# Pair-interaction tower: embedding high/low split moved after a single transpose, low weight halves moved to GpSimd, three left-product slots, one Z bank, and most of the first top layer overlapped with the interaction loop

A Trainium2 kernel in raw Bass, reviewed for correctness before it was run.

## The reference

~~~python
import numpy as np
import jax
import jax.numpy as jnp
def _softmax(x, axis=-1):
    return jax.nn.softmax(x, axis=axis)
def _gelu(x):
    return jax.nn.gelu(x, approximate=True)
def _silu(x):
    return jax.nn.silu(x)
def _sigmoid(x):
    return jax.nn.sigmoid(x)
def _layernorm(x, axis=-1, eps=1e-05):
    m = jnp.mean(x, axis=axis, keepdims=True)
    v = jnp.var(x, axis=axis, keepdims=True)
    return (x - m) / jnp.sqrt(v + eps)
def _scatter_add(tgt, idx, src, axis=0):
    return tgt.at[idx].add(src)
def _segment_sum(src, seg, n):
    return jax.ops.segment_sum(src, seg, n)
kernel_name = 'mk_dlrm_tower_d1_rec_r8_9b0e6f'
def setup_inputs(seed: int=0):
    np.random.seed(seed)
    _w = jnp.asarray
    def _rec_inputs():
        import jax
        import jax.numpy as jnp
        _tk = jax.random.key(seed)
        dense_ctx = jax.random.normal(jax.random.fold_in(_tk, 190), (512, 16), jnp.float32)
        ids = jnp.stack([jax.random.randint(jax.random.fold_in(_tk, 200 + f), (512,), 0, v, jnp.int32) for f, v in enumerate([1000, 1000, 125000, 12500, 12500, 125000, 1250, 12500, 125000, 1000, 1000, 1250, 1000, 12500, 1250, 1000, 1250, 12500, 1000, 1000, 1000, 12500, 1000, 1250, 12500, 1250, 1000, 12500, 1000, 1000, 1250, 1250])], axis=1)
        tbl_0 = 0.05 * jax.random.normal(jax.random.fold_in(_tk, 500 + 0), (1000, 64), jnp.float32)
        tbl_1 = 0.05 * jax.random.normal(jax.random.fold_in(_tk, 500 + 1), (1000, 64), jnp.float32)
        tbl_2 = 0.05 * jax.random.normal(jax.random.fold_in(_tk, 500 + 2), (125000, 64), jnp.float32)
        tbl_3 = 0.05 * jax.random.normal(jax.random.fold_in(_tk, 500 + 3), (12500, 64), jnp.float32)
        tbl_4 = 0.05 * jax.random.normal(jax.random.fold_in(_tk, 500 + 4), (12500, 64), jnp.float32)
        tbl_5 = 0.05 * jax.random.normal(jax.random.fold_in(_tk, 500 + 5), (125000, 64), jnp.float32)
        tbl_6 = 0.05 * jax.random.normal(jax.random.fold_in(_tk, 500 + 6), (1250, 64), jnp.float32)
        tbl_7 = 0.05 * jax.random.normal(jax.random.fold_in(_tk, 500 + 7), (12500, 64), jnp.float32)
        tbl_8 = 0.05 * jax.random.normal(jax.random.fold_in(_tk, 500 + 8), (125000, 64), jnp.float32)
        tbl_9 = 0.05 * jax.random.normal(jax.random.fold_in(_tk, 500 + 9), (1000, 64), jnp.float32)
        tbl_10 = 0.05 * jax.random.normal(jax.random.fold_in(_tk, 500 + 10), (1000, 64), jnp.float32)
        tbl_11 = 0.05 * jax.random.normal(jax.random.fold_in(_tk, 500 + 11), (1250, 64), jnp.float32)
        tbl_12 = 0.05 * jax.random.normal(jax.random.fold_in(_tk, 500 + 12), (1000, 64), jnp.float32)
        tbl_13 = 0.05 * jax.random.normal(jax.random.fold_in(_tk, 500 + 13), (12500, 64), jnp.float32)
        tbl_14 = 0.05 * jax.random.normal(jax.random.fold_in(_tk, 500 + 14), (1250, 64), jnp.float32)
        tbl_15 = 0.05 * jax.random.normal(jax.random.fold_in(_tk, 500 + 15), (1000, 64), jnp.float32)
        tbl_16 = 0.05 * jax.random.normal(jax.random.fold_in(_tk, 500 + 16), (1250, 64), jnp.float32)
        tbl_17 = 0.05 * jax.random.normal(jax.random.fold_in(_tk, 500 + 17), (12500, 64), jnp.float32)
        tbl_18 = 0.05 * jax.random.normal(jax.random.fold_in(_tk, 500 + 18), (1000, 64), jnp.float32)
        tbl_19 = 0.05 * jax.random.normal(jax.random.fold_in(_tk, 500 + 19), (1000, 64), jnp.float32)
        tbl_20 = 0.05 * jax.random.normal(jax.random.fold_in(_tk, 500 + 20), (1000, 64), jnp.float32)
        tbl_21 = 0.05 * jax.random.normal(jax.random.fold_in(_tk, 500 + 21), (12500, 64), jnp.float32)
        tbl_22 = 0.05 * jax.random.normal(jax.random.fold_in(_tk, 500 + 22), (1000, 64), jnp.float32)
        tbl_23 = 0.05 * jax.random.normal(jax.random.fold_in(_tk, 500 + 23), (1250, 64), jnp.float32)
        tbl_24 = 0.05 * jax.random.normal(jax.random.fold_in(_tk, 500 + 24), (12500, 64), jnp.float32)
        tbl_25 = 0.05 * jax.random.normal(jax.random.fold_in(_tk, 500 + 25), (1250, 64), jnp.float32)
        tbl_26 = 0.05 * jax.random.normal(jax.random.fold_in(_tk, 500 + 26), (1000, 64), jnp.float32)
        tbl_27 = 0.05 * jax.random.normal(jax.random.fold_in(_tk, 500 + 27), (12500, 64), jnp.float32)
        tbl_28 = 0.05 * jax.random.normal(jax.random.fold_in(_tk, 500 + 28), (1000, 64), jnp.float32)
        tbl_29 = 0.05 * jax.random.normal(jax.random.fold_in(_tk, 500 + 29), (1000, 64), jnp.float32)
        tbl_30 = 0.05 * jax.random.normal(jax.random.fold_in(_tk, 500 + 30), (1250, 64), jnp.float32)
        tbl_31 = 0.05 * jax.random.normal(jax.random.fold_in(_tk, 500 + 31), (1250, 64), jnp.float32)
        _rk = jax.random.fold_in(_tk, 7)
        W_top1 = 0.0441942 * jax.random.normal(jax.random.fold_in(_tk, 801), (512, 512), jnp.float32)
        W_top2 = 0.0441942 * jax.random.normal(jax.random.fold_in(_tk, 802), (512, 256), jnp.float32)
        W_top3 = 0.0625 * jax.random.normal(jax.random.fold_in(_tk, 803), (256, 1), jnp.float32)
        b_top1 = jnp.zeros((512,), jnp.float32)
        b_top2 = jnp.zeros((256,), jnp.float32)
        return (dense_ctx, ids, tbl_0, tbl_1, tbl_2, tbl_3, tbl_4, tbl_5, tbl_6, tbl_7, tbl_8, tbl_9, tbl_10, tbl_11, tbl_12, tbl_13, tbl_14, tbl_15, tbl_16, tbl_17, tbl_18, tbl_19, tbl_20, tbl_21, tbl_22, tbl_23, tbl_24, tbl_25, tbl_26, tbl_27, tbl_28, tbl_29, tbl_30, tbl_31, W_top1, b_top1, W_top2, b_top2, W_top3)
    dense_ctx, ids, tbl_0, tbl_1, tbl_2, tbl_3, tbl_4, tbl_5, tbl_6, tbl_7, tbl_8, tbl_9, tbl_10, tbl_11, tbl_12, tbl_13, tbl_14, tbl_15, tbl_16, tbl_17, tbl_18, tbl_19, tbl_20, tbl_21, tbl_22, tbl_23, tbl_24, tbl_25, tbl_26, tbl_27, tbl_28, tbl_29, tbl_30, tbl_31, W_top1, b_top1, W_top2, b_top2, W_top3 = _rec_inputs()
    def _L0_rec_setup():
        import jax, jax.numpy as jnp
        import numpy as np
        key = jax.random.key(seed)
        k1, k2 = jax.random.split(key)
        B, F, D = (512, 32, 64)
        P = F * (F - 1) // 2
        x = jax.random.normal(k1, (B, F, D), dtype=jnp.float32)
        W = jax.random.normal(k2, (P, D, D), dtype=jnp.float32) * (1.0 / np.sqrt(D))
        return {'x': x, 'W': W}
    _L0_rec_all = _L0_rec_setup()
    _L0_rec_in = {k: v for k, v in _L0_rec_all.items() if k in ('W',)}
    del _L0_rec_all
    return {'dense_ctx': dense_ctx, 'ids': ids, 'tbl_0': tbl_0, 'tbl_1': tbl_1, 'tbl_2': tbl_2, 'tbl_3': tbl_3, 'tbl_4': tbl_4, 'tbl_5': tbl_5, 'tbl_6': tbl_6, 'tbl_7': tbl_7, 'tbl_8': tbl_8, 'tbl_9': tbl_9, 'tbl_10': tbl_10, 'tbl_11': tbl_11, 'tbl_12': tbl_12, 'tbl_13': tbl_13, 'tbl_14': tbl_14, 'tbl_15': tbl_15, 'tbl_16': tbl_16, 'tbl_17': tbl_17, 'tbl_18': tbl_18, 'tbl_19': tbl_19, 'tbl_20': tbl_20, 'tbl_21': tbl_21, 'tbl_22': tbl_22, 'tbl_23': tbl_23, 'tbl_24': tbl_24, 'tbl_25': tbl_25, 'tbl_26': tbl_26, 'tbl_27': tbl_27, 'tbl_28': tbl_28, 'tbl_29': tbl_29, 'tbl_30': tbl_30, 'tbl_31': tbl_31, 'W_top1': W_top1, 'b_top1': b_top1, 'W_top2': W_top2, 'b_top2': b_top2, 'W_top3': W_top3, 'L0_rec_W': _L0_rec_in['W']}
def reference(dense_ctx, ids, tbl_0, tbl_1, tbl_2, tbl_3, tbl_4, tbl_5, tbl_6, tbl_7, tbl_8, tbl_9, tbl_10, tbl_11, tbl_12, tbl_13, tbl_14, tbl_15, tbl_16, tbl_17, tbl_18, tbl_19, tbl_20, tbl_21, tbl_22, tbl_23, tbl_24, tbl_25, tbl_26, tbl_27, tbl_28, tbl_29, tbl_30, tbl_31, W_top1, b_top1, W_top2, b_top2, W_top3, L0_rec_W):
    import jax
    import jax.numpy as jnp
    def _L0_rec_ref(x, W):
        import jax, jax.numpy as jnp
        import numpy as np
        F = x.shape[1]
        idx_i, idx_j = np.triu_indices(F, k=1)
        xi = x[:, idx_i, :]
        xj = x[:, idx_j, :]
        left = jnp.einsum('bpd,pde->bpe', xi, W)
        out = jnp.sum(left * xj, axis=-1)
        return out
    e = jnp.stack([tbl_0[ids[:, 0]], tbl_1[ids[:, 1]], tbl_2[ids[:, 2]], tbl_3[ids[:, 3]], tbl_4[ids[:, 4]], tbl_5[ids[:, 5]], tbl_6[ids[:, 6]], tbl_7[ids[:, 7]], tbl_8[ids[:, 8]], tbl_9[ids[:, 9]], tbl_10[ids[:, 10]], tbl_11[ids[:, 11]], tbl_12[ids[:, 12]], tbl_13[ids[:, 13]], tbl_14[ids[:, 14]], tbl_15[ids[:, 15]], tbl_16[ids[:, 16]], tbl_17[ids[:, 17]], tbl_18[ids[:, 18]], tbl_19[ids[:, 19]], tbl_20[ids[:, 20]], tbl_21[ids[:, 21]], tbl_22[ids[:, 22]], tbl_23[ids[:, 23]], tbl_24[ids[:, 24]], tbl_25[ids[:, 25]], tbl_26[ids[:, 26]], tbl_27[ids[:, 27]], tbl_28[ids[:, 28]], tbl_29[ids[:, 29]], tbl_30[ids[:, 30]], tbl_31[ids[:, 31]]], axis=1)
    z = _L0_rec_ref(e, L0_rec_W)
    z = z.reshape(z.shape[0], -1)
    h = jnp.concatenate([z, dense_ctx], axis=1)
    h = jnp.maximum(h @ W_top1 + b_top1, 0.0)
    h = jnp.maximum(h @ W_top2 + b_top2, 0.0)
    y = h @ W_top3
    return y
_drawn_inputs = setup_inputs
def setup_inputs(seed=0):
    import zlib
    import numpy as np
    out = dict(_drawn_inputs(seed))
    spreads = {'b_top1': (0.0, 0.1), 'b_top2': (0.0, 0.1)}
    factors = {}
    for name, (base, spread) in spreads.items():
        noise = np.random.default_rng([zlib.crc32(name.encode()), seed]).standard_normal(out[name].shape)
        drawn = base * np.exp(spread * noise) if base else spread * noise
        out[name] = jnp.asarray(drawn.astype(out[name].dtype))
    for name, factor in factors.items():
        out[name] = (out[name] * factor).astype(out[name].dtype)
    return out
~~~

## The kernel before

This version passed the check below.

~~~python
import concourse.bass as bass
from concourse import mybir
from contextlib import ExitStack
FP32 = mybir.dt.float32
FP32R = mybir.dt.float32r
INT32 = mybir.dt.int32
ALU = mybir.AluOpType
ACT = mybir.ActivationFunctionType
BATCH, TABLES, DIM, DENSE = 512, 32, 64, 16
PAIRS = TABLES // 2
HIDDEN1, HIDDEN2 = 512, 256
P = 128
BTILES = BATCH // P
ZTILES = 4
COLGROUPS = 4
UNITS_PER_ZTILE = 64
INTERACTIONS = TABLES * (TABLES - 1) // 2
UNITS = PAIRS * PAIRS
UNIT = 2 * DIM
CHUNK = 8 * UNIT
def weight_row(i, j):
    return i * (2 * TABLES - i - 1) // 2 + (j - i - 1)
def blocks():
    out, unit = [], 0
    for b in range(PAIRS):
        for a in range(b + 1):
            out.append((a, b, unit))
            unit += 1 if a == b else 2
    assert unit == UNITS == ZTILES * UNITS_PER_ZTILE
    return out
def z_place(unit):
    q, v = divmod(unit, UNITS_PER_ZTILE)
    return q, v % COLGROUPS, v // COLGROUPS
def layout():
    import numpy as np
    weights = np.full(UNITS * 2, -1)
    rows = np.zeros((ZTILES, P), np.int64)
    place = np.zeros((DENSE, ZTILES, P), np.float32)
    for a, b, unit in blocks():
        for s in range(1 if a == b else 2):
            q, cg, pos = z_place(unit + s)
            for h in range(2):
                row = 32 * cg + 2 * pos + h
                if a == b and h == 0:
                    rows[q, row] = INTERACTIONS + a
                    place[a, q, row] = 1.0
                else:
                    rows[q, row] = weight_row(2 * a + s, 2 * b + h)
                    weights[2 * (unit + s) + h] = rows[q, row]
    return weights, rows, place.reshape(DENSE, ZTILES * P)
def tower(nc, t, out):
    work = blocks()
    NB = len(work)
    CHUNKS = UNITS * UNIT // CHUNK
    NE, NS, NR, NW, NM = 4, 2, 3, 5, 4
    PARTS = 3
    done_with = [max(k for k, (_, _, unit) in enumerate(work) if unit * UNIT // CHUNK <= c) for c in range(CHUNKS)]
    ends = [k for k, (a, b, unit) in enumerate(work) if unit % UNITS_PER_ZTILE + (1 if a == b else 2) >= UNITS_PER_ZTILE]
    first = [b * (b + 1) // 2 for b in range(PAIRS)]
    after = [first[b] - 1 - (4 if b >= 7 else 0) for b in range(PAIRS)]
    def due(k):
        return [b for b in range(PAIRS) if after[b] == k]
    def chunks_due(k):
        return [c for c in range(CHUNKS) if (done_with[c - NW] if c >= NW else -1) == k]
    with ExitStack() as ctx:
        def sb(name, shape, dt=FP32):
            return ctx.enter_context(nc.sbuf_tensor(name, shape, dt))
        def sem(name):
            return ctx.enter_context(nc.semaphore(name))
        ids = sb("ids", [P, BTILES, TABLES], INT32)
        emb = sb("emb", [P, NE, BTILES, P])
        embS = sb("embS", [P, NS, BTILES * 2, 2, DIM], FP32R)
        embT = sb("embT", [P, PAIRS, BATCH])
        embHL = sb("embHL", [P, TABLES, BATCH], FP32R)
        w = sb("w", [P, NR, CHUNK])
        wH = sb("wH", [P, NW, CHUNK], FP32R)
        wL = sb("wL", [P, NW, CHUNK], FP32R)
        prod = sb("prod", [P, NM, 2, BATCH])
        ident = sb("ident", [P, P])
        sel = sb("sel", [P, 16, 32])
        place = sb("place", [DENSE, ZTILES * P])
        denseT = sb("denseT", [DENSE, BATCH])
        zT = sb("zT", [P, ZTILES, BATCH])
        w1 = sb("w1", [P, ZTILES, HIDDEN1])
        w2 = sb("w2", [P, HIDDEN1 // P, HIDDEN2])
        w3 = sb("w3", [P, HIDDEN2 // P])
        b1 = sb("b1", [P, HIDDEN1 // P])
        b2 = sb("b2", [P, HIDDEN2 // P])
        h1 = embT[:, 0:HIDDEN1 // P, :]
        h2 = embT[:, HIDDEN1 // P:(HIDDEN1 + HIDDEN2) // P, :]
        y = embT[0:1, (HIDDEN1 + HIDDEN2) // P, :]
        ps = ctx.enter_context(nc.psum_tensor("ps", [P, 8, BATCH], FP32))
        LEFT, TR, Z = [0, 2], [4, 5], [6, 7]
        ids_in = sem("ids_in")
        dense_in = sem("dense_in")
        top_in = sem("top_in")
        emb_in = [sem(f"emb_in{n}") for n in range(NE)]
        w_in = [sem(f"w_in{n}") for n in range(NR)]
        ident_set = sem("ident_set")
        sel_set = sem("sel_set")
        wH_ready = sem("wH_ready")
        wL_ready = sem("wL_ready")
        embH_ready = sem("embH_ready")
        embL_ready = sem("embL_ready")
        transposed = sem("transposed")
        embT_ready = sem("embT_ready")
        left_ready = sem("left_ready")
        prod_ready = sem("prod_ready")
        summed = sem("summed")
        zT_ready = sem("zT_ready")
        h1_done = sem("h1_done")
        h1_ready = sem("h1_ready")
        h2_done = sem("h2_done")
        h2_ready = sem("h2_ready")
        y_done = sem("y_done")
        y_ready = sem("y_ready")
        stored = sem("stored")
        block = ctx.enter_context(nc.Block())
        @block.sync
        def _(sp):
            sp.dma_start(ids[:, :, :], t["ids"]).then_inc(ids_in, 16)
            for c in range(CHUNKS):
                if c >= NR:
                    sp.wait_ge(wL_ready, c - NR + 1)
                for s in range(2):
                    sp.dma_start(w[s * DIM:(s + 1) * DIM, c % NR, :],
                                 t["L0_rec_W"][:, c * CHUNK:(c + 1) * CHUNK]).then_inc(w_in[c % NR], 16)
                if c == 0:
                    sp.dma_start(denseT[:, :], t["dense_ctx"]).then_inc(dense_in, 16)
                    sp.dma_start(place[:, :], t["place"]).then_inc(dense_in, 16)
                if c == NW:
                    sp.dma_start(w1[:, :, :], t["W_top1"]).then_inc(top_in, 16)
                    sp.dma_start(w2[:, :, :], t["W_top2"]).then_inc(top_in, 16)
                    sp.dma_start(w3[:, :], t["W_top3"]).then_inc(top_in, 16)
                    sp.dma_start(b1[:, :], t["b_top1"]).then_inc(top_in, 16)
                    sp.dma_start(b2[:, :], t["b_top2"]).then_inc(top_in, 16)
            sp.wait_ge(y_ready, 1)
            sp.dma_start(out, y).then_inc(stored, 16)
            sp.wait_ge(stored, 16)
        @block.gpsimd
        def _(pool):
            nc.gpsimd.memset(ident[:, :], 0.0).then_inc(ident_set, 1)
            pool.wait_ge(ident_set, 1)
            nc.gpsimd.affine_select(out=ident[:, :], in_=ident[:, :], compare_op=ALU.not_equal, fill=1.0, base=0,
                                    pattern=[[-1, P]], channel_multiplier=1).then_inc(ident_set, 1)
            pool.wait_ge(ids_in, 16)
            for b in range(PAIRS):
                if b >= NE:
                    pool.wait_ge(embL_ready, b - NE + 1)
                    pool.wait_ge(transposed, PARTS * (b - NE) + 1)
                for f in (2 * b, 2 * b + 1):
                    for n in range(BTILES):
                        nc.gpsimd.indirect_dma_start(
                            out=emb[:, b % NE, n, (f % 2) * DIM:(f % 2 + 1) * DIM], out_offset=None,
                            in_=t[f"tbl_{f}"],
                            in_offset=bass.IndirectOffsetOnAxis(ap=ids[:, n, f:f + 1], axis=0),
                        ).then_inc(emb_in[b % NE], 16)
        @block.tensor
        def _(pe):
            def transpose_pair(b):
                for p in range(PARTS):
                    x = PARTS * b + p
                    if x >= 2:
                        pe.wait_ge(embT_ready, x - 1)
                    if p == 0:
                        pe.wait_ge(emb_in[b % NE], 16 * 2 * BTILES * (b // NE + 1))
                    if p == 1:
                        pe.wait_ge(embL_ready, b + 1)
                    for n in range(BTILES):
                        if p == 0:
                            src = emb[:, b % NE, n, :]
                        else:
                            src = embS[:, b % NS, 2 * n + p - 1, :, :].rearrange("p h d -> p (h d)").bitcast(FP32)
                        last = nc.tensor.transpose(ps[:, TR[x % 2], n * P:(n + 1) * P], src, ident[:, :])
                    last.then_inc(transposed, 1)
            def left(k):
                a, b, unit = work[k]
                pe.wait_ge(embT_ready, PARTS * (b + 1))
                if k >= 2:
                    pe.wait_ge(prod_ready, k - 1)
                for s in range(1 if a == b else 2):
                    c, at = divmod((unit + s) * UNIT, CHUNK)
                    pe.wait_ge(wL_ready, c + 1)
                    for n, part in enumerate((wH, wL)):
                        last = nc.tensor.matmul(ps[:, LEFT[k % 2] + s, :], part[:, c % NW, at:at + UNIT],
                                                embHL[:, 2 * a + s, :], start=n == 0, stop=n == 1)
                last.then_inc(left_ready, 1)
            opened = set()
            def total(k):
                a, b, unit = work[k]
                pe.wait_ge(prod_ready, k + 1)
                for s in range(1 if a == b else 2):
                    q, cg, pos = z_place(unit + s)
                    if q not in opened:
                        opened.add(q)
                        if q >= 2:
                            pe.wait_ge(zT_ready, q - 1)
                        nc.tensor.matmul(ps[:, Z[q % 2], :], place[:, q * P:(q + 1) * P], denseT[:, :],
                                         start=True, stop=False, skip_group_check=True)
                    r = slice(DIM, P) if a == b else slice(0, P)
                    last = nc.tensor.matmul(ps[32 * cg:32 * cg + 32, Z[q % 2], :], sel[r, pos, :],
                                            prod[r, k % NM, s, :], start=False, stop=pos == 15, skip_group_check=True)
                last.then_inc(summed, 1)
            pe.wait_ge(ident_set, 2)
            pe.wait_ge(sel_set, 3)
            pe.wait_ge(dense_in, 32)
            transpose_pair(0)
            for m in range(0, NB + 2, 2):
                for k in range(m, min(m + 2, NB)):
                    left(k)
                    for b in due(k):
                        transpose_pair(b)
                for k in range(max(m - 2, 0), m):
                    total(k)
            pe.wait_ge(top_in, 80)
            pe.wait_ge(zT_ready, ZTILES)
            for m in range(HIDDEN1 // P):
                for q in range(ZTILES):
                    last = nc.tensor.matmul(ps[:, m, :], w1[:, q, m * P:(m + 1) * P], zT[:, q, :],
                                            start=q == 0, stop=q == ZTILES - 1)
                last.then_inc(h1_done, 1)
            for m in range(HIDDEN2 // P):
                for q in range(HIDDEN1 // P):
                    pe.wait_ge(h1_ready, q + 1)
                    last = nc.tensor.matmul(ps[:, 4 + m, :], w2[:, q, m * P:(m + 1) * P], h1[:, q, :],
                                            start=q == 0, stop=q == HIDDEN1 // P - 1)
                last.then_inc(h2_done, 1)
            for q in range(HIDDEN2 // P):
                pe.wait_ge(h2_ready, q + 1)
                last = nc.tensor.matmul(ps[0:1, 6, :], w3[:, q:q + 1], h2[:, q, :],
                                        start=q == 0, stop=q == HIDDEN2 // P - 1)
            last.then_inc(y_done, 1)
        @block.vector
        def _(dve):
            def weights_lo(c):
                dve.wait_ge(wH_ready, c + 1)
                if c >= NW:
                    dve.wait_ge(left_ready, done_with[c - NW] + 1)
                nc.vector.tensor_tensor(wL[:, c % NW, :], w[:, c % NR, :], wH[:, c % NW, :].bitcast(FP32),
                                        ALU.subtract).then_inc(wL_ready, 1)
            def pair_lo(b):
                dve.wait_ge(embH_ready, b + 1)
                nc.vector.tensor_tensor(embS[:, b % NS, :, 1, :],
                                        emb[:, b % NE, :, :].rearrange("p n (f d) -> p (n f) d", f=2),
                                        embS[:, b % NS, :, 0, :].bitcast(FP32), ALU.subtract).then_inc(embL_ready, 1)
            nc.vector.memset(sel[:, :, :], 0.0).then_inc(sel_set, 1)
            dve.wait_ge(sel_set, 1)
            flat = sel[:, :, :].rearrange("p a c -> p (a c)")
            nc.vector.memset(flat[0:DIM, 0:511:34], 1.0).then_inc(sel_set, 1)
            nc.vector.memset(flat[DIM:P, 1:512:34], 1.0).then_inc(sel_set, 1)
            for c in chunks_due(-1):
                weights_lo(c)
            pair_lo(0)
            for k, (a, b, unit) in enumerate(work):
                dve.wait_ge(left_ready, k + 1)
                if k >= NM:
                    dve.wait_ge(summed, k - NM + 1)
                bank = LEFT[k % 2]
                if a == b:
                    nc.vector.tensor_tensor(prod[DIM:P, k % NM, 0, :], ps[DIM:P, bank, :], embT[DIM:P, b, :],
                                            ALU.mult).then_inc(prod_ready, 1)
                else:
                    nc.vector.tensor_tensor(prod[:, k % NM, :, :], ps[:, bank:bank + 2, :],
                                            embT[:, b:b + 1, :].broadcast_to([P, 2, BATCH]),
                                            ALU.mult).then_inc(prod_ready, 1)
                for n in due(k):
                    pair_lo(n)
                for c in chunks_due(k):
                    weights_lo(c)
            dve.wait_ge(y_done, 1)
            nc.vector.tensor_copy(y, ps[0:1, 6, :]).then_inc(y_ready, 1)
        @block.scalar
        def _(act):
            def weights_hi(c):
                act.wait_ge(w_in[c % NR], 32 * (c // NR + 1))
                if c >= NW:
                    act.wait_ge(left_ready, done_with[c - NW] + 1)
                nc.scalar.copy(wH[:, c % NW, :], w[:, c % NR, :]).then_inc(wH_ready, 1)
            def pair_hi(b):
                act.wait_ge(emb_in[b % NE], 16 * 2 * BTILES * (b // NE + 1))
                if b >= NS:
                    act.wait_ge(transposed, PARTS * (b - NS + 1))
                nc.scalar.copy(embS[:, b % NS, :, 0, :],
                               emb[:, b % NE, :, :].rearrange("p n (f d) -> p (n f) d", f=2)).then_inc(embH_ready, 1)
            def pair_out(b):
                for p in range(PARTS):
                    act.wait_ge(transposed, PARTS * b + p + 1)
                    dst = embT[:, b, :] if p == 0 else embHL[:, 2 * b + p - 1, :]
                    nc.scalar.copy(dst, ps[:, TR[(PARTS * b + p) % 2], :]).then_inc(embT_ready, 1)
            def z_out(q):
                act.wait_ge(summed, ends[q] + 1)
                nc.scalar.copy(zT[:, q, :], ps[:, Z[q % 2], :]).then_inc(zT_ready, 1)
            for c in chunks_due(-1):
                weights_hi(c)
            pair_hi(0)
            pair_out(0)
            for k in range(NB):
                for b in due(k):
                    pair_hi(b)
                    pair_out(b)
                for c in chunks_due(k):
                    weights_hi(c)
                if k - 4 in ends:
                    z_out(ends.index(k - 4))
            z_out(ZTILES - 1)
            act.wait_ge(top_in, 80)
            for m in range(HIDDEN1 // P):
                act.wait_ge(h1_done, m + 1)
                nc.scalar.activation(h1[:, m, :], ps[:, m, :], ACT.Relu, bias=b1[:, m:m + 1]).then_inc(h1_ready, 1)
            for m in range(HIDDEN2 // P):
                act.wait_ge(h2_done, m + 1)
                nc.scalar.activation(h2[:, m, :], ps[:, 4 + m, :], ACT.Relu, bias=b2[:, m:m + 1]).then_inc(h2_ready, 1)
def kernel(**inputs):
    import numpy as np
    import concourse.bacc as bacc
    from concourse.bass_utils import run_bass_kernel_spmd
    def tiled(a):
        a = a.reshape(-1, P, a.shape[-1])
        return a.transpose(1, 0, 2)
    nc = bacc.Bacc("TRN2", target_bir_lowering=False, num_devices=1)
    weights, rows, place = layout()
    x = {name: np.asarray(a) for name, a in inputs.items()}
    arrays = {f"tbl_{f}": x[f"tbl_{f}"] for f in range(TABLES)}
    arrays["ids"] = tiled(x["ids"])
    arrays["dense_ctx"] = x["dense_ctx"].T
    w = np.zeros((DIM, 2 * UNITS, DIM), x["L0_rec_W"].dtype)
    w[:, weights >= 0] = x["L0_rec_W"][weights[weights >= 0]].transpose(1, 0, 2)
    arrays["L0_rec_W"] = w.reshape(DIM, UNITS * UNIT)
    arrays["W_top1"] = tiled(x["W_top1"][rows.reshape(-1)])
    arrays["W_top2"] = tiled(x["W_top2"])
    arrays["W_top3"] = x["W_top3"].reshape(-1, P).T
    arrays["b_top1"] = x["b_top1"].reshape(-1, P).T
    arrays["b_top2"] = x["b_top2"].reshape(-1, P).T
    arrays["place"] = place
    arrays = {name: np.ascontiguousarray(a) for name, a in arrays.items()}
    t = {name: nc.dram_tensor(f"in_{name}", a.shape, mybir.dt.from_np(a.dtype), kind="ExternalInput").ap()
         for name, a in arrays.items()}
    out = nc.dram_tensor("out_y", (1, BATCH), FP32, kind="ExternalOutput").ap()
    tower(nc, t, out)
    r = run_bass_kernel_spmd(nc, [{f"in_{name}": a for name, a in arrays.items()}], core_ids=[0])
    return r.results[0]["out_y"].reshape(BATCH, 1)
~~~

## The change

The change takes work off the critical engines. Each embedding pair is transposed once, and its high and low FP32R halves are cut straight from PSUM by ScalarE and VectorE. GpSimd computes the low weight halves after the first six chunks. The freed PSUM banks give the left products three slots. The block order keeps two-unit blocks on even units, so none straddles a Z tile, and one Z bank serves all four tiles. The first three quarters of the first top layer run inside the interaction loop, into storage reused from `emb`, so only the last quarter remains for the tail.

~~~diff
--- before.py
+++ after.py
@@ -22,9 +22,9 @@
     return i * (2 * TABLES - i - 1) // 2 + (j - i - 1)
 def blocks():
     out, unit = [], 0
     for b in range(PAIRS):
-        for a in range(b + 1):
+        for a in ([b] + list(range(b)) if b % 2 else range(b + 1)):
             out.append((a, b, unit))
             unit += 1 if a == b else 2
     assert unit == UNITS == ZTILES * UNITS_PER_ZTILE
     return out
@@ -51,14 +51,16 @@
 def tower(nc, t, out):
     work = blocks()
     NB = len(work)
     CHUNKS = UNITS * UNIT // CHUNK
-    NE, NS, NR, NW, NM = 4, 2, 3, 5, 4
-    PARTS = 3
+    NE, NR, NW, NL, NM = 4, 3, 6, 3, 4
+    LAG = 4
     done_with = [max(k for k, (_, _, unit) in enumerate(work) if unit * UNIT // CHUNK <= c) for c in range(CHUNKS)]
-    ends = [k for k, (a, b, unit) in enumerate(work) if unit % UNITS_PER_ZTILE + (1 if a == b else 2) >= UNITS_PER_ZTILE]
-    first = [b * (b + 1) // 2 for b in range(PAIRS)]
-    after = [first[b] - 1 - (4 if b >= 7 else 0) for b in range(PAIRS)]
+    ends = [k for k, (a, b, unit) in enumerate(work) if (unit + (1 if a == b else 2)) % UNITS_PER_ZTILE == 0]
+    after = [b * (b + 1) // 2 - 1 - (4 if b >= 7 else 0) for b in range(PAIRS)]
+    DVE_CHUNKS = NW
+    split_after = [min(PAIRS - 1, work[done_with[c - NW]][1] + 2) if c >= DVE_CHUNKS else None for c in range(CHUNKS)]
+    early = [ends[ZTILES - 2] + LAG + 6 + 4 * m for m in range(HIDDEN1 // P)]
     def due(k):
         return [b for b in range(PAIRS) if after[b] == k]
     def chunks_due(k):
         return [c for c in range(CHUNKS) if (done_with[c - NW] if c >= NW else -1) == k]
@@ -68,9 +70,8 @@
         def sem(name):
             return ctx.enter_context(nc.semaphore(name))
         ids = sb("ids", [P, BTILES, TABLES], INT32)
         emb = sb("emb", [P, NE, BTILES, P])
-        embS = sb("embS", [P, NS, BTILES * 2, 2, DIM], FP32R)
         embT = sb("embT", [P, PAIRS, BATCH])
         embHL = sb("embHL", [P, TABLES, BATCH], FP32R)
         w = sb("w", [P, NR, CHUNK])
         wH = sb("wH", [P, NW, CHUNK], FP32R)
@@ -88,41 +89,50 @@
         b2 = sb("b2", [P, HIDDEN2 // P])
         h1 = embT[:, 0:HIDDEN1 // P, :]
         h2 = embT[:, HIDDEN1 // P:(HIDDEN1 + HIDDEN2) // P, :]
         y = embT[0:1, (HIDDEN1 + HIDDEN2) // P, :]
+        h1_part = emb[:, :, :, :].rearrange("p s n c -> p s (n c)")
         ps = ctx.enter_context(nc.psum_tensor("ps", [P, 8, BATCH], FP32))
-        LEFT, TR, Z = [0, 2], [4, 5], [6, 7]
+        LEFT, TR, Z = [0, 2, 4], 6, 7
         ids_in = sem("ids_in")
         dense_in = sem("dense_in")
         top_in = sem("top_in")
         emb_in = [sem(f"emb_in{n}") for n in range(NE)]
         w_in = [sem(f"w_in{n}") for n in range(NR)]
         ident_set = sem("ident_set")
         sel_set = sem("sel_set")
         wH_ready = sem("wH_ready")
-        wL_ready = sem("wL_ready")
-        embH_ready = sem("embH_ready")
-        embL_ready = sem("embL_ready")
+        wL_dve = sem("wL_dve")
+        wL_pool = sem("wL_pool")
         transposed = sem("transposed")
         embT_ready = sem("embT_ready")
+        embLo_ready = sem("embLo_ready")
         left_ready = sem("left_ready")
         prod_ready = sem("prod_ready")
         summed = sem("summed")
         zT_ready = sem("zT_ready")
+        part_done = sem("part_done")
+        part_ready = sem("part_ready")
         h1_done = sem("h1_done")
+        h1_added = sem("h1_added")
         h1_ready = sem("h1_ready")
         h2_done = sem("h2_done")
         h2_ready = sem("h2_ready")
         y_done = sem("y_done")
         y_ready = sem("y_ready")
         stored = sem("stored")
         block = ctx.enter_context(nc.Block())
+        def wait_split(eng, c):
+            if c < DVE_CHUNKS:
+                eng.wait_ge(wL_dve, c + 1)
+            else:
+                eng.wait_ge(wL_pool, c - DVE_CHUNKS + 1)
         @block.sync
         def _(sp):
             sp.dma_start(ids[:, :, :], t["ids"]).then_inc(ids_in, 16)
             for c in range(CHUNKS):
                 if c >= NR:
-                    sp.wait_ge(wL_ready, c - NR + 1)
+                    wait_split(sp, c - NR)
                 for s in range(2):
                     sp.dma_start(w[s * DIM:(s + 1) * DIM, c % NR, :],
                                  t["L0_rec_W"][:, c * CHUNK:(c + 1) * CHUNK]).then_inc(w_in[c % NR], 16)
                 if c == 0:
@@ -145,45 +155,41 @@
                                     pattern=[[-1, P]], channel_multiplier=1).then_inc(ident_set, 1)
             pool.wait_ge(ids_in, 16)
             for b in range(PAIRS):
                 if b >= NE:
-                    pool.wait_ge(embL_ready, b - NE + 1)
-                    pool.wait_ge(transposed, PARTS * (b - NE) + 1)
+                    pool.wait_ge(transposed, b - NE + 1)
                 for f in (2 * b, 2 * b + 1):
                     for n in range(BTILES):
                         nc.gpsimd.indirect_dma_start(
                             out=emb[:, b % NE, n, (f % 2) * DIM:(f % 2 + 1) * DIM], out_offset=None,
                             in_=t[f"tbl_{f}"],
                             in_offset=bass.IndirectOffsetOnAxis(ap=ids[:, n, f:f + 1], axis=0),
                         ).then_inc(emb_in[b % NE], 16)
+                for c in range(CHUNKS):
+                    if split_after[c] == b:
+                        pool.wait_ge(wH_ready, c + 1)
+                        pool.wait_ge(left_ready, done_with[c - NW] + 1)
+                        nc.gpsimd.tensor_tensor(wL[:, c % NW, :], w[:, c % NR, :], wH[:, c % NW, :].bitcast(FP32),
+                                                ALU.subtract).then_inc(wL_pool, 1)
         @block.tensor
         def _(pe):
             def transpose_pair(b):
-                for p in range(PARTS):
-                    x = PARTS * b + p
-                    if x >= 2:
-                        pe.wait_ge(embT_ready, x - 1)
-                    if p == 0:
-                        pe.wait_ge(emb_in[b % NE], 16 * 2 * BTILES * (b // NE + 1))
-                    if p == 1:
-                        pe.wait_ge(embL_ready, b + 1)
-                    for n in range(BTILES):
-                        if p == 0:
-                            src = emb[:, b % NE, n, :]
-                        else:
-                            src = embS[:, b % NS, 2 * n + p - 1, :, :].rearrange("p h d -> p (h d)").bitcast(FP32)
-                        last = nc.tensor.transpose(ps[:, TR[x % 2], n * P:(n + 1) * P], src, ident[:, :])
-                    last.then_inc(transposed, 1)
+                pe.wait_ge(emb_in[b % NE], 16 * 2 * BTILES * (b // NE + 1))
+                if b >= 1:
+                    pe.wait_ge(embLo_ready, 2 * b)
+                for n in range(BTILES):
+                    last = nc.tensor.transpose(ps[:, TR, n * P:(n + 1) * P], emb[:, b % NE, n, :], ident[:, :])
+                last.then_inc(transposed, 1)
             def left(k):
                 a, b, unit = work[k]
-                pe.wait_ge(embT_ready, PARTS * (b + 1))
-                if k >= 2:
-                    pe.wait_ge(prod_ready, k - 1)
+                pe.wait_ge(embLo_ready, 2 * ((a if a < b else b) + 1))
+                if k >= NL:
+                    pe.wait_ge(prod_ready, k - NL + 1)
                 for s in range(1 if a == b else 2):
                     c, at = divmod((unit + s) * UNIT, CHUNK)
-                    pe.wait_ge(wL_ready, c + 1)
+                    wait_split(pe, c)
                     for n, part in enumerate((wH, wL)):
-                        last = nc.tensor.matmul(ps[:, LEFT[k % 2] + s, :], part[:, c % NW, at:at + UNIT],
+                        last = nc.tensor.matmul(ps[:, LEFT[k % NL] + s, :], part[:, c % NW, at:at + UNIT],
                                                 embHL[:, 2 * a + s, :], start=n == 0, stop=n == 1)
                 last.then_inc(left_ready, 1)
             opened = set()
             def total(k):
@@ -192,71 +198,84 @@
                 for s in range(1 if a == b else 2):
                     q, cg, pos = z_place(unit + s)
                     if q not in opened:
                         opened.add(q)
-                        if q >= 2:
-                            pe.wait_ge(zT_ready, q - 1)
-                        nc.tensor.matmul(ps[:, Z[q % 2], :], place[:, q * P:(q + 1) * P], denseT[:, :],
+                        if q >= 1:
+                            pe.wait_ge(zT_ready, q)
+                        nc.tensor.matmul(ps[:, Z, :], place[:, q * P:(q + 1) * P], denseT[:, :],
                                          start=True, stop=False, skip_group_check=True)
                     r = slice(DIM, P) if a == b else slice(0, P)
-                    last = nc.tensor.matmul(ps[32 * cg:32 * cg + 32, Z[q % 2], :], sel[r, pos, :],
+                    last = nc.tensor.matmul(ps[32 * cg:32 * cg + 32, Z, :], sel[r, pos, :],
                                             prod[r, k % NM, s, :], start=False, stop=pos == 15, skip_group_check=True)
                 last.then_inc(summed, 1)
             pe.wait_ge(ident_set, 2)
             pe.wait_ge(sel_set, 3)
             pe.wait_ge(dense_in, 32)
             transpose_pair(0)
-            for m in range(0, NB + 2, 2):
-                for k in range(m, min(m + 2, NB)):
-                    left(k)
-                    for b in due(k):
-                        transpose_pair(b)
-                for k in range(max(m - 2, 0), m):
-                    total(k)
-            pe.wait_ge(top_in, 80)
+            totals = 0
+            for k in range(NB):
+                left(k)
+                for b in due(k):
+                    transpose_pair(b)
+                if k in early:
+                    m = early.index(k)
+                    if m == 0:
+                        pe.wait_ge(top_in, 80)
+                        pe.wait_ge(zT_ready, ZTILES - 1)
+                        pe.wait_ge(embLo_ready, TABLES)
+                    else:
+                        pe.wait_ge(part_ready, m)
+                    for q in range(ZTILES - 1):
+                        last = nc.tensor.matmul(ps[:, TR, :], w1[:, q, m * P:(m + 1) * P], zT[:, q, :],
+                                                start=q == 0, stop=q == ZTILES - 2)
+                    last.then_inc(part_done, 1)
+                if k % 2:
+                    while totals <= k - LAG + 1:
+                        total(totals)
+                        totals += 1
+            while totals < NB:
+                total(totals)
+                totals += 1
             pe.wait_ge(zT_ready, ZTILES)
             for m in range(HIDDEN1 // P):
-                for q in range(ZTILES):
-                    last = nc.tensor.matmul(ps[:, m, :], w1[:, q, m * P:(m + 1) * P], zT[:, q, :],
-                                            start=q == 0, stop=q == ZTILES - 1)
-                last.then_inc(h1_done, 1)
-            for m in range(HIDDEN2 // P):
-                for q in range(HIDDEN1 // P):
-                    pe.wait_ge(h1_ready, q + 1)
+                nc.tensor.matmul(ps[:, m, :], w1[:, ZTILES - 1, m * P:(m + 1) * P], zT[:, ZTILES - 1, :],
+                                 start=True, stop=True).then_inc(h1_done, 1)
+            for q in range(HIDDEN1 // P):
+                pe.wait_ge(h1_ready, q + 1)
+                for m in range(HIDDEN2 // P):
                     last = nc.tensor.matmul(ps[:, 4 + m, :], w2[:, q, m * P:(m + 1) * P], h1[:, q, :],
                                             start=q == 0, stop=q == HIDDEN1 // P - 1)
-                last.then_inc(h2_done, 1)
+                    if q == HIDDEN1 // P - 1:
+                        last.then_inc(h2_done, 1)
             for q in range(HIDDEN2 // P):
                 pe.wait_ge(h2_ready, q + 1)
                 last = nc.tensor.matmul(ps[0:1, 6, :], w3[:, q:q + 1], h2[:, q, :],
                                         start=q == 0, stop=q == HIDDEN2 // P - 1)
             last.then_inc(y_done, 1)
         @block.vector
         def _(dve):
-            def weights_lo(c):
-                dve.wait_ge(wH_ready, c + 1)
-                if c >= NW:
-                    dve.wait_ge(left_ready, done_with[c - NW] + 1)
-                nc.vector.tensor_tensor(wL[:, c % NW, :], w[:, c % NR, :], wH[:, c % NW, :].bitcast(FP32),
-                                        ALU.subtract).then_inc(wL_ready, 1)
             def pair_lo(b):
-                dve.wait_ge(embH_ready, b + 1)
-                nc.vector.tensor_tensor(embS[:, b % NS, :, 1, :],
-                                        emb[:, b % NE, :, :].rearrange("p n (f d) -> p (n f) d", f=2),
-                                        embS[:, b % NS, :, 0, :].bitcast(FP32), ALU.subtract).then_inc(embL_ready, 1)
+                dve.wait_ge(embT_ready, 3 * (b + 1))
+                for h in range(2):
+                    here, there = slice(h * DIM, (h + 1) * DIM), slice((1 - h) * DIM, (2 - h) * DIM)
+                    nc.vector.tensor_tensor(embHL[there, 2 * b + h, :], ps[here, TR, :],
+                                            embHL[here, 2 * b + h, :].bitcast(FP32),
+                                            ALU.subtract).then_inc(embLo_ready, 1)
             nc.vector.memset(sel[:, :, :], 0.0).then_inc(sel_set, 1)
             dve.wait_ge(sel_set, 1)
             flat = sel[:, :, :].rearrange("p a c -> p (a c)")
             nc.vector.memset(flat[0:DIM, 0:511:34], 1.0).then_inc(sel_set, 1)
             nc.vector.memset(flat[DIM:P, 1:512:34], 1.0).then_inc(sel_set, 1)
-            for c in chunks_due(-1):
-                weights_lo(c)
+            for c in range(DVE_CHUNKS):
+                dve.wait_ge(wH_ready, c + 1)
+                nc.vector.tensor_tensor(wL[:, c, :], w[:, c % NR, :], wH[:, c, :].bitcast(FP32),
+                                        ALU.subtract).then_inc(wL_dve, 1)
             pair_lo(0)
             for k, (a, b, unit) in enumerate(work):
                 dve.wait_ge(left_ready, k + 1)
                 if k >= NM:
                     dve.wait_ge(summed, k - NM + 1)
-                bank = LEFT[k % 2]
+                bank = LEFT[k % NL]
                 if a == b:
                     nc.vector.tensor_tensor(prod[DIM:P, k % NM, 0, :], ps[DIM:P, bank, :], embT[DIM:P, b, :],
                                             ALU.mult).then_inc(prod_ready, 1)
                 else:
@@ -264,10 +283,13 @@
                                             embT[:, b:b + 1, :].broadcast_to([P, 2, BATCH]),
                                             ALU.mult).then_inc(prod_ready, 1)
                 for n in due(k):
                     pair_lo(n)
-                for c in chunks_due(k):
-                    weights_lo(c)
+            for m in range(HIDDEN1 // P):
+                dve.wait_ge(h1_done, m + 1)
+                if m == 0:
+                    dve.wait_ge(part_ready, HIDDEN1 // P)
+                nc.vector.tensor_tensor(h1_part[:, m, :], ps[:, m, :], h1_part[:, m, :], ALU.add).then_inc(h1_added, 1)
             dve.wait_ge(y_done, 1)
             nc.vector.tensor_copy(y, ps[0:1, 6, :]).then_inc(y_ready, 1)
         @block.scalar
         def _(act):
@@ -275,39 +297,38 @@
                 act.wait_ge(w_in[c % NR], 32 * (c // NR + 1))
                 if c >= NW:
                     act.wait_ge(left_ready, done_with[c - NW] + 1)
                 nc.scalar.copy(wH[:, c % NW, :], w[:, c % NR, :]).then_inc(wH_ready, 1)
-            def pair_hi(b):
-                act.wait_ge(emb_in[b % NE], 16 * 2 * BTILES * (b // NE + 1))
-                if b >= NS:
-                    act.wait_ge(transposed, PARTS * (b - NS + 1))
-                nc.scalar.copy(embS[:, b % NS, :, 0, :],
-                               emb[:, b % NE, :, :].rearrange("p n (f d) -> p (n f) d", f=2)).then_inc(embH_ready, 1)
             def pair_out(b):
-                for p in range(PARTS):
-                    act.wait_ge(transposed, PARTS * b + p + 1)
-                    dst = embT[:, b, :] if p == 0 else embHL[:, 2 * b + p - 1, :]
-                    nc.scalar.copy(dst, ps[:, TR[(PARTS * b + p) % 2], :]).then_inc(embT_ready, 1)
+                act.wait_ge(transposed, b + 1)
+                for h in range(2):
+                    here = slice(h * DIM, (h + 1) * DIM)
+                    nc.scalar.copy(embHL[here, 2 * b + h, :], ps[here, TR, :]).then_inc(embT_ready, 1)
+                nc.scalar.copy(embT[:, b, :], ps[:, TR, :]).then_inc(embT_ready, 1)
             def z_out(q):
                 act.wait_ge(summed, ends[q] + 1)
-                nc.scalar.copy(zT[:, q, :], ps[:, Z[q % 2], :]).then_inc(zT_ready, 1)
+                nc.scalar.copy(zT[:, q, :], ps[:, Z, :]).then_inc(zT_ready, 1)
             for c in chunks_due(-1):
                 weights_hi(c)
-            pair_hi(0)
             pair_out(0)
             for k in range(NB):
                 for b in due(k):
-                    pair_hi(b)
                     pair_out(b)
                 for c in chunks_due(k):
                     weights_hi(c)
-                if k - 4 in ends:
-                    z_out(ends.index(k - 4))
+                if k in early:
+                    m = early.index(k)
+                    if m == 0:
+                        act.wait_ge(top_in, 80)
+                    act.wait_ge(part_done, m + 1)
+                    nc.scalar.activation(h1_part[:, m, :], ps[:, TR, :], ACT.Identity,
+                                         bias=b1[:, m:m + 1]).then_inc(part_ready, 1)
+                if k - LAG - 1 in ends:
+                    z_out(ends.index(k - LAG - 1))
             z_out(ZTILES - 1)
-            act.wait_ge(top_in, 80)
             for m in range(HIDDEN1 // P):
-                act.wait_ge(h1_done, m + 1)
-                nc.scalar.activation(h1[:, m, :], ps[:, m, :], ACT.Relu, bias=b1[:, m:m + 1]).then_inc(h1_ready, 1)
+                act.wait_ge(h1_added, m + 1)
+                nc.scalar.activation(h1[:, m, :], h1_part[:, m, :], ACT.Relu).then_inc(h1_ready, 1)
             for m in range(HIDDEN2 // P):
                 act.wait_ge(h2_done, m + 1)
                 nc.scalar.activation(h2[:, m, :], ps[:, 4 + m, :], ACT.Relu, bias=b2[:, m:m + 1]).then_inc(h2_ready, 1)
 def kernel(**inputs):
~~~

## The check

The check is the build for the chip, then a run in the instruction-level simulator with its race detector on. The run must end, and the outputs must be finite and agree with the reference within bounds. The ways it can end:

A. it passes
B. a data race: two accesses to the same memory (SBUF, PSUM or DRAM) that nothing orders, a PSUM bank conflict among them
C. a semaphore race: a wait that different increments can meet, or an increment or clear that is not ordered with a wait and can change what the wait sees
D. deadlock or hang: instructions wait on each other for ever, whether the build finds the cycle, the simulator stops, or the run times out
E. NaN or inf turns up in an output or on the way
F. wrong values: finite, but they differ from the reference by more than the check allows
G. a read of memory that was never written or still holds another tile's data, or an access out of bounds
H. the build refuses the kernel: no space, an operand or instruction that the hardware rules do not allow, or a check of the builder such as low-precision accumulation
I. the chip stops the program with an error

## The review, before the run

**Schedule numbers.** Column `b` starts at unit b² and at work index b(b+1)/2. The new order puts every two-unit block on an even unit. `ends` is [35, 69, 102, 135]. `after` is 31 for b=8, 40 for b=9, 73 for b=12, 100 for b=14 and 115 for b=15. `early` is [112, 116, 120, 124].

**Z bank handover (least trusted).**
- There is now one Z bank, so `total` opening tile q does `pe.wait_ge(zT_ready, q)`.
- PE runs totals on odd k up to `k - LAG + 1`. At k=39 it runs total(35) and total(36).
- work[36] is (0, 8, 64), which opens q=1, so PE waits for `zT_ready` >= 1.
- ScalarE runs `z_out(0)` where `k - LAG - 1 in ends`, which is its k=40.
- In that trip `for b in due(k): pair_out(b)` comes first, and due(40) is [9]. `pair_out(9)` waits for `transposed` >= 10.
- Only pairs 0 to 8 are transposed by then. `transpose_pair(9)` is in PE's k=40 trip, behind the total(36) where PE is stopped.
- PE waits for ScalarE and ScalarE waits for PE. VectorE finishes prod 39 and stops at `left_ready` >= 41. This is a cycle.
- The later handovers escape it. For ends[1]=69, PE blocks in trip 73 after `transpose_pair(12)`, and ScalarE copies at 74. For 102, PE blocks in trip 107 with nothing unmet ahead of `z_out(2)`.

**Early first layer.** A second cycle stands behind the first. At k=112 PE does `pe.wait_ge(embLo_ready, TABLES)`, that is 32. `pair_lo` gives two increments per pair, and only pairs 0 to 14 are transposed by then, so the count stops at 30. `transpose_pair(15)` comes at k=115, later in the same PE stream. The products reuse bank 6, so they need an order after its readers.

**Checked and found safe.**
- TR bank 6: `transpose_pair(b)` waits for `embLo_ready` >= 2b. `pair_lo` waits for `embT_ready` >= 3(b+1), so ScalarE's three reads and VectorE's two are ordered before the overwrite, and the two engines do not read the bank together.
- LEFT banks 0–5: left(k) waits for `prod_ready` >= k-2, so the slot's previous product has been read.
- `prod`: product k waits for `summed` >= k-3, which matches four slots. Totals lag little enough that this alone does not lock.
- `embT` in the product: VectorE ran `pair_lo(b)` before column b, so it has seen ScalarE's copy.
- `emb` gathers wait for `transposed` >= b-NE+1, and PE is now the only reader in the loop.
- `w`: SP waits for the split of chunk c-3. That split waited for `wH_ready`, so both readers are done.
- `wH`, `wL`: each rewrite waits for `left_ready` >= done_with[c-6]+1, and PE had already waited for that chunk's split.
- Counts: `wL_dve` reaches 6 and `wL_pool` 26. `wait_split` indexes them correctly, and `split_after` never decreases. Pool splits wait only on earlier work.
- `w_in`, `emb_in`, `top_in`: every wait is for the full total, and reuse follows a wait on that total.
- Layout: the odd table has its high half on partitions 64–127 and its low half on 0–63. `w` holds the weights in both halves, so the sum is unchanged.
- Operands: in `pair_lo` both inputs share a start partition and only one is in PSUM. GpSimd touches SBUF only, as the Trainium skill's PSUM page requires.
- Space: dropping `embS` saves 8 KiB per partition and the sixth weight slot costs 8 KiB. The total stays near 212,000 bytes, as in the version that passed.
- Numerics: the split arithmetic is the same as before.

The build looks acceptable, and no unordered access appears before k=39. The first failure is therefore the circular wait at k=39/40.

Chances: A 2%, B 2%, C 1%, D 91%, E 0.5%, F 1%, G 0.5%, H 2%, I 0%.

Forecast: D

## The result

The version deadlocked.

~~~text
DeadlockException: Deadlock detected!
simulate(): machine quiescent with 21 timeline(s) still parked — deadlock:
  core 0 I-1092: parked on DeviceAcquire { device: Engine { engine: PE, component: WAIT_STAGE }, role: OTHER, parts: DeviceParts { mask: 65535, mode: 0 } }
  core 0 I-1092: parked on SemWait { wait: SyncWait { sync_type: semaphore, id: 121, ant_name: Some("zT_ready"), wait_mode: sem_ge_imm, wait_value: Some(1), wait_reg: None }, receive_overhead_ns: 29 }
  core 0 I-1093: parked on DeviceAcquire { device: Engine { engine: PE, component: WAIT_STAGE }, role: OTHER, parts: DeviceParts { mask: 65535, mode: 0 } }
  core 0 I-1094: parked on DeviceAcquire { device: Engine { engine: PE, component: WAIT_STAGE }, role: OTHER, parts: DeviceParts { mask: 65535, mode: 0 } }
  core 0 I-1097: parked on DeviceAcquire { device: Engine { engine: PE, component: WAIT_STAGE }, role: OTHER, parts: DeviceParts { mask: 65535, mode: 0 } }
  core 0 I-112: parked on SemWait { wait: SyncWait { sync_type: semaphore, id: 114, ant_name: Some("wL_pool"), wait_mode: sem_ge_imm, wait_value: Some(10), wait_reg: None }, receive_overhead_ns: 0 }
  core 0 I-2375: parked on SemWait { wait: SyncWait { sync_type: semaphore, id: 118, ant_name: Some("left_ready"), wait_mode: sem_ge_imm, wait_value: Some(41), wait_reg: None }, receive_overhead_ns: 11 }
  core 0 I-2772: parked on SemWait { wait: SyncWait { sync_type: semaphore, id: 115, ant_name: Some("transposed"), wait_mode: sem_ge_imm, wait_value: Some(10), wait_reg: None }, receive_overhead_ns: 8 }
  core 0 I-2773: parked on DeviceAcquire { device: Engine { engine: Activation, component: WAIT_STAGE }, role: OTHER, parts: DeviceParts { mask: 65535, mode: 0 } }
  core 0 I-2774: parked on DeviceAcquire { device: Engine { engine: Activation, component: WAIT_STAGE }, role: OTHER, parts: DeviceParts { mask: 65535, mode: 0 } }
  core 0 I-2776: parked on DeviceAcquire { device: Engine { engine: Activation, component: WAIT_STAGE }, role: OTHER, parts: DeviceParts { mask: 65535, mode: 0 } }
  core 0 I-2778: parked on DeviceAcquire { device: Engine { engine: Activation, component: WAIT_STAGE }, role: OTHER, parts: DeviceParts { mask: 65535, mode: 0 } }
  core 0 I-463: parked on SemWait { wait: SyncWait { sync_type: semaphore, id: 112, ant_name: Some("wH_ready"), wait_mode: sem_ge_imm, wait_value: Some(16), wait_reg: None }, receive_overhead_ns: 8 }
  Core 0: ACT waits for PE, PE waits for ACT.
[cut]
~~~

## The repair

A later version passed the same check. Against the failing version:

~~~diff
--- before.py
+++ after.py
@@ -59,9 +59,12 @@
     after = [b * (b + 1) // 2 - 1 - (4 if b >= 7 else 0) for b in range(PAIRS)]
     DVE_CHUNKS = NW
     split_after = [min(PAIRS - 1, work[done_with[c - NW]][1] + 2) if c >= DVE_CHUNKS else None for c in range(CHUNKS)]
-    early = [ends[ZTILES - 2] + LAG + 6 + 4 * m for m in range(HIDDEN1 // P)]
+    early = [max(ends[ZTILES - 2] + LAG, after[-1]) + 4 + 3 * m for m in range(HIDDEN1 // P)]
     def due(k):
         return [b for b in range(PAIRS) if after[b] == k]
+    def sums_due(k):
+        last = NB if k == NB - 1 else k - LAG + 2
+        return range(max(0, k - LAG), last) if k % 2 else range(0)
     def chunks_due(k):
         return [c for c in range(CHUNKS) if (done_with[c - NW] if c >= NW else -1) == k]
     with ExitStack() as ctx:
@@ -211,7 +214,6 @@
             pe.wait_ge(sel_set, 3)
             pe.wait_ge(dense_in, 32)
             transpose_pair(0)
-            totals = 0
             for k in range(NB):
                 left(k)
                 for b in due(k):
@@ -228,13 +230,8 @@
                         last = nc.tensor.matmul(ps[:, TR, :], w1[:, q, m * P:(m + 1) * P], zT[:, q, :],
                                                 start=q == 0, stop=q == ZTILES - 2)
                     last.then_inc(part_done, 1)
-                if k % 2:
-                    while totals <= k - LAG + 1:
-                        total(totals)
-                        totals += 1
-            while totals < NB:
-                total(totals)
-                totals += 1
+                for m in sums_due(k):
+                    total(m)
             pe.wait_ge(zT_ready, ZTILES)
             for m in range(HIDDEN1 // P):
                 nc.tensor.matmul(ps[:, m, :], w1[:, ZTILES - 1, m * P:(m + 1) * P], zT[:, ZTILES - 1, :],
@@ -322,8 +319,9 @@
                     act.wait_ge(part_done, m + 1)
                     nc.scalar.activation(h1_part[:, m, :], ps[:, TR, :], ACT.Identity,
                                          bias=b1[:, m:m + 1]).then_inc(part_ready, 1)
-                if k - LAG - 1 in ends:
-                    z_out(ends.index(k - LAG - 1))
+                for q in range(ZTILES - 1):
+                    if ends[q] in sums_due(k):
+                        z_out(q)
             z_out(ZTILES - 1)
             for m in range(HIDDEN1 // P):
                 act.wait_ge(h1_added, m + 1)
~~~

## Which parts matter

Each of these was run through the same check:

- only the part of the repair at lines 62 to 65 (from `early = [ends[ZTILES - 2] + LAG + 6 + 4 * m for m in range(HIDDEN1 // `) of the failing version: deadlocked, as before
- the repair without its part at lines 214 to 214 (from `totals = 0`) of the failing version: passed the check
- the repair without its part at lines 325 to 326 (from `if k - LAG - 1 in ends:`) of the failing version: deadlocked, as before

## Why

**The fault.** The version has one Z bank, so opening Z tile q must wait until ScalarE has copied tile q-1 out. ScalarE's copy of tile 0 was placed one trip after the point where PE needs it, behind a wait on work that PE issues later.

The counts are as follows. Column b starts at work index b(b+1)/2 and unit b². Unit 64 is therefore work index 36, and `ends[0]` is 35. `after[9]` is 45 - 1 - 4 = 40.

PE in code order:
- Trip 39 runs `left(39)`. Then `while totals <= k - LAG + 1` runs total(35) and total(36). Total(36) is the first block of tile 1 and reaches `pe.wait_ge(zT_ready, q)` with q=1. This is the waiter.
- Trip 40 would run `left(40)` and then `transpose_pair(9)`, which raises `transposed` to 10. This is what the other side needs, and it comes later.

ScalarE in code order:
- Trip 40 first runs `pair_out(9)`, whose `act.wait_ge(transposed, b + 1)` asks for 10. This is the waiter.
- Later in the same trip, `if k - LAG - 1 in ends:` holds (40 - 5 = 35) and `z_out(0)` would raise `zT_ready` to 1. Its own condition, `summed` >= 36, is already supplied by total(35).

So PE waits for ScalarE and ScalarE waits for PE. The tool shows `zT_ready` parked at 1, `transposed` parked at 10, and `ACT waits for PE, PE waits for ACT.`

The other semaphore waits follow from this:
- `left_ready` 41 is VectorE in trip 40.
- `wH_ready` 16 is GpSimd on chunk 15. ScalarE would convert that chunk only in trip 43, since `done_with[9]` is 43.
- `wL_pool` 10 is SP before loading chunk 18, which needs that same chunk 15 split.

The earlier version had two Z banks and waited only when opening tile 2 or later. Opening tile 1 waited for no copy.

**What cures it.** The ScalarE lines `if ends[q] in sums_due(k):` place each of the first three copies in the trip in which PE issues the last total of that tile. `sums_due(39)` is 35 and 36, so `z_out(0)` now runs in ScalarE's trip 39, before `pair_out(9)`. In that trip only `weights_hi(14)` stands ahead of it. That needs its chunk's load, which the failing run had already got past, and `left_ready` >= 40, which `left(39)` supplies before PE stops. This removes the cycle and does not merely quiet the check.

The repair without these lines still deadlocked, so they are needed. The new `early` formula and the definition of `sums_due` alone also deadlocked.

**What is unrelated.** The `totals = 0` line is inert: the repair with it kept passed. By count, the rewritten PE loop issues the same totals in the same order as before, the last three now in trip 135 instead of after the loop. It mainly lets both engines use one schedule function. The repair without the PE loop rewrite was not run.

**A second cycle by count.** `early[0]` was 112, where PE waits for `embLo_ready` >= 32. Only pairs 0 to 14 have been transposed by then, so the count cannot pass 30. `transpose_pair(15)` stands at trip 115 of the same PE stream. The new formula gives 119, 122, 125 and 128, all after it. In the failing version the first cycle stopped the run before this one could show, and the other two failing runs already had the new formula. The ScalarE repair with the old `early` was not run, so no run confirms it. The runs also do not say whether the closer spacing of 3 matters.

## On a chip

Yes: the cycle is made of semaphore waits in two in-order engine streams, so a chip would hang until the execute timed out. This rests on the code and on the Trainium skill's TensorE page, which says that only weight loads are pulled ahead and that matmuls, of which a transpose is one, keep program order; no run on a chip is shown.

## The review in hindsight

The review was right in letter and cause. The deciding step was to turn the schedule formulas into trip numbers: total(36) opening tile 1 in PE's trip 39, `z_out(0)` in ScalarE's trip 40, and "due(40) is [9]". It then read ScalarE's trip body in order, with `pair_out` ahead of `z_out`, and found `transpose_pair(9)` behind PE's stopping point. The values it named, `zT_ready` 1, `transposed` 10 and `left_ready` 41, are among those the tool printed.

It also checked the handovers after `ends[1]` and `ends[2]` separately and found no cycle there. The counts bear that out: `transpose_pair(12)` precedes the totals of PE's trip 73.

The second cycle, at `early[0]` = 112, follows from the code and the repair moves those trips. No run isolates it, so it remains a count rather than an observed failure.

## What to carry to other kernels

When a change removes a spare buffer, list each new handover wait and write out, with trip numbers, what stands before the releasing instruction in the other engine's stream. A release that is one trip late can be harmless at one handover, as after `ends[1]` here, and fatal at another where a wait on the blocked engine stands ahead of it in that trip, so check every handover. Deriving the producer's and consumer's trips from one shared schedule function, as the repair does, keeps the trip numbers aligned; the order inside each trip still has to be checked. After finding one cycle, keep counting, because the first deadlock can hide a later one.
